# A change to a kernel

A Trainium2 kernel in raw Bass. Each change is traced through the code before it is run; then its result is given, and at the end why.

## The inputs

From the reference program:

~~~python
kernel_name = 'mk_adaln_d2_jaxref_r8_429ca6'
~~~

The reference program's inputs, by name, type and shape:

~~~text
L0_attn_x: float32 [32, 256, 128]
L0_attn_w_q: float32 [128, 128]
L0_attn_w_k: float32 [128, 128]
L0_attn_w_v: float32 [128, 128]
L0_attn_g_q: float32 [8]
L0_attn_g_k: float32 [8]
L0_attn_w_o: float32 [128, 128]
L0_attn_b_o: float32 [128]
L0_attn_gamma: float32 [128]
L0_attn_beta: float32 [128]
L0_ffn_controller: float32 [128, 32, 4]
L0_ffn_f1: float32 [128, 32, 4, 32]
L0_ffn_bias: float32 [32, 4, 32]
L0_ffn_f2: float32 [32, 4, 32, 128]
L0_c: float32 [32, 128]
L0_wmod: float32 [128, 768]
L1_attn_Wq: float32 [128, 128]
L1_attn_bq: float32 [128]
L1_attn_Wk: float32 [128, 128]
L1_attn_bk: float32 [128]
L1_attn_Wv: float32 [128, 128]
L1_attn_bv: float32 [128]
L1_attn_Wo: float32 [128, 128]
L1_attn_bo: float32 [128]
L1_ffn_w1_w: float32 [512, 128]
L1_ffn_w1_s: float32 [512]
L1_ffn_w2_w: float32 [512, 128]
L1_ffn_w2_s: float32 [512]
L1_ffn_h1_w: float32 [512, 512]
L1_ffn_h1_s: float32 [512]
L1_ffn_h2_w: float32 [512, 512]
L1_ffn_h2_s: float32 [512]
L1_ffn_w3_w: float32 [128, 512]
L1_ffn_w3_s: float32 [128]
L1_c: float32 [32, 128]
L1_wmod: float32 [128, 768]
~~~

## The kernel

This version passes the check below. Parts that the changes do not touch are left out, as marked.

~~~python
from contextlib import ExitStack
import numpy as np
import concourse.bass as bass
from concourse import mybir
F32 = mybir.dt.float32
F32R = mybir.dt.float32r
F16 = mybir.dt.float16
BF16 = mybir.dt.bfloat16
I32 = mybir.dt.int32
ALU = mybir.AluOpType
ACT = mybir.ActivationFunctionType
AX = mybir.AxisListType
# ... lines 13 to 17 left out
H = 16
HD = D // H
# ... lines 20 to 228 left out
def attention_0(nc, ctx, dram, sbuf, psum):
# ... lines 230 to 256 left out
    stack = [sb(f"stack{i}", [P, 2, TT * H, 4, HD], F16) for i in range(2)]
# ... lines 258 to 275 left out
    hi_done, lo_done, key_stacked, query_stacked, qT_done, kT_done = map(
        sem, ("hi", "lo", "key_stacked", "query_stacked", "qT", "kT"))
# ... lines 278 to 369 left out
    def part(p, i):
        return stack[p][:, :, :, i, :].rearrange("p k h d -> p (k h) d")
    def normed():
        return qkn[:, :, :, :].rearrange("p k t (h d) -> p (k t h) d", d=HD)
    def run():
        with nc.Block() as block:
# ... lines 376 to 394 left out
            def _(pe):
# ... lines 396 to 420 left out
                def turn_keys(n, p):
                    pe.wait_ge(key_stacked, n + 1)
                    pe.wait_ge(values_done, n + 1)
                    pe.wait_ge(logits_done, up_to(n + 2))
                    for t in range(TT):
                        for g in range(G):
                            last = nc.tensor.transpose(PT16[:, g * T + t * P:g * T + (t + 1) * P],
                                                       stack[p][:, 1, t * H + G * g:t * H + G * (g + 1), :, :].rearrange("p h s d -> p (h s d)"),
                                                       ident16[:, :])
                    last.then_inc(kstack_psum, 1)
                def turn_queries(n, p):
                    pe.wait_ge(kT_done, n + 1)
                    pe.wait_ge(query_stacked, n + 1)
                    for t in range(TT):
                        for g in range(G):
                            last = nc.tensor.transpose(PT16[:, g * T + t * P:g * T + (t + 1) * P],
                                                       stack[p][:, 0, t * H + G * g:t * H + G * (g + 1), :, :].rearrange("p h s d -> p (h s d)"),
# ... lines 438 to 477 left out
                def step(b, p):
                    if isinstance(b, int) and b == -2:
                        pe.wait_ge(wg_done, 2)
                    for pair in range(CHUNKS // 2):
                        if there(b):
                            scores(b, p, 2 * pair)
                            scores(b, p, 2 * pair + 1)
                        if pair == 0:
                            if there(b - 1):
                                heads(b - 1, 1 - p, G - 1)
                            if isinstance(b, int) and b == B:
                                bound_sums(pe)
                            if there(b + 2):
                                project_qk(b + 2)
                            if there(b + 2) or there(b + 1):
                                project_logits_v(b, p)
                        elif there(b):
                            heads(b, p, pair - 1)
                        if pair == 1 and there(b + 1):
                            turn_keys(b + 1, 1 - p)
                        if pair == 2:
                            if there(b + 1):
                                turn_queries(b + 1, 1 - p)
                            if there(b):
                                turn_gates(b, p)
                        if pair == 3:
                            if there(b - 1):
                                project_out(b - 1, 1 - p)
                            if there(b + 3):
                                turn(b + 3)
                every(pe, step)
            @block.scalar
            def _(act):
                def square(n):
                    act.wait_ge(qk_psum, n + 1)
                    wait(act, norm2_done, n)
                    nc.scalar.activation(squares[:, :, :].rearrange("p a d -> p (a d)"), PQ, ACT.Square).then_inc(squares_done, 1)
                def gate(n, p):
                    act.wait_ge(gate_in_done, n + 1)
                    wait(act, gates_done, n)
                    nc.scalar.activation(gate_tanh[:, :, :, :].rearrange("p k t v -> p t k v"),
                                         gate_in[:, :].rearrange("p (t k v) -> p t k v", t=TT, k=2),
                                         ACT.Tanh, scale=0.5 / SPLIT_SCALE).then_inc(gate_tanh_done, 1)
                    wait(act, gates_psum, n - 1)
                    wait(act, values_done, n)
                    act.wait_ge(gate_tanh_done, n + 1)
                    nc.scalar.activation(gate_k[:, :], gate_tanh[:, 1, :, :].rearrange("p t v -> p (t v)"), ACT.Identity,
                                         bias=gate_k_bias, scale=0.375)
                    nc.scalar.activation(gate_q[p][:, :, :].rearrange("p t (v d) -> p (t v) d", d=HD),
                                         gate_tanh[:, 0, :, :].rearrange("p t v -> p (t v)").unsqueeze(2).broadcast_to([P, TT * H, HD]),
                                         ACT.Identity, bias=gate_q_bias, scale=0.1875).then_inc(gates_done, 1)
                def gT_out(n):
                    act.wait_ge(gates_psum, n + 1)
                    wait(act, oT_done, n)
                    nc.scalar.copy(gT[:, :], PG).then_inc(gT_done, 1)
                def prob(b, c):
                    act.wait_ge(scores_ready, b * CHUNKS + (c + 1))
                    wait(act, heads_done, b * G + (c // 2 - 1))
                    nc.scalar.activation(probs[:, c % 4, :, :, 0:T].rearrange("p r k q -> p (r k) q"),
                                         SC[c % 2].rearrange("p (a q) -> p a q", q=T), ACT.Tanh,
                                         bias=tanh_bias, scale=SHARPNESS / SPLIT_SCALE ** 2).then_inc(probs_ready, 1)
                def step(b, p):
                    for c in range(CHUNKS):
                        if there(b):
                            prob(b, c)
                        if c == 0 and there(b + 1):
                            gate(b + 1, 1 - p)
                        if c == 1 and there(b + 2):
                            square(b + 2)
                        if c == 5 and there(b):
                            gT_out(b)
                every(act, step)
            @block.gpsimd
            def _(pool):
                def gate_out(n, p):
                    pool.wait_ge(mod_gate_loaded[p], n * 8 + (16 - 8 * p))
                    wait(pool, projected, n - 1)
                    nc.gpsimd.tensor_tensor(wo_gated[p][:, :], wo[:, :], mod_gate[p][:, 0, :], ALU.mult).then_inc(wo_done, 1)
                    pool.wait_ge(xhat_done, n + 1)
                    nc.gpsimd.tensor_tensor(tiles(n), tiles(n), mod_gate[p][:, 1:2, :].broadcast_to([P, TT, D]),
# ... lines 558 to 566 stand in the diff
                    if fresh:
                        norm_1(pool, b + 3)
                        modulate(pool, b + 3, 1 - p)
                    if there(b):
                        gate_out(b, p)
# ... lines 572 to 578 stand in the diff
            @block.vector
            def _(dve):
                def turned_out(n, p):
                    dve.wait_ge(turned, n + 1)
                    wait(dve, vl_psum, n)
                    nc.vector.tensor_copy(hT[p][:, :], PT[:, 0:T]).then_inc(hT_done, 1)
                    nc.vector.tensor_scalar(xnT[:, :], PT[:, T:2 * T], gammacol[:, :], betacol[:, :], ALU.mult, ALU.add).then_inc(xnT_done, 1)
                def square_sums(n):
                    dve.wait_ge(squares_done, n + 1)
                    wait(dve, newton, n * RSQRT_STEPS)
                    nc.vector.tensor_reduce(norm2[:, :], squares[:, :, :], AX.X, ALU.add).then_inc(norm2_done, 1)
                def newton_step(n, k):
                    if k == 1:
                        dve.wait_ge(norm2_done, n + 1)
                        ins = nc.vector.tensor_scalar(norm2c[:, :], norm2[:, :], NORM_FLOOR, (RSQRT_LEAD * SPLIT_SCALE) ** -2, ALU.max, ALU.mult)
                    else:
                        dve.wait_ge(newton, n * RSQRT_STEPS + (k - 1))
                    if k == 2:
                        ins = nc.vector.tensor_scalar(seed[:, :].bitcast(I32), norm2c[:, :].bitcast(I32), -0.5, RSQRT_MAGIC,
                                                      ALU.mult, ALU.add)
                    if k == 3:
                        ins = nc.vector.tensor_tensor(nw[0][:, :], seed[:, :], seed[:, :], ALU.mult)
                    if k == 4:
                        ins = nc.vector.tensor_tensor(nw[1][:, :], nw[0][:, :], norm2c[:, :], ALU.mult)
                    if k == 5:
                        ins = nc.vector.scalar_tensor_tensor(out=nw[2][:, :], in0=nw[1][:, :], scalar=-10.0 / 3.0, in1=nw[1][:, :],
                                                             op0=ALU.add, op1=ALU.mult)
                    if k == 6:
                        ins = nc.vector.scalar_tensor_tensor(out=nw[3][:, :], in0=nw[2][:, :], scalar=5.0, in1=seed[:, :],
                                                             op0=ALU.add, op1=ALU.mult)
                    if k == 7:
                        ins = nc.vector.tensor_tensor(nw[4][:, :], nw[3][:, :], nw[3][:, :], ALU.mult)
                    if k == 8:
                        ins = nc.vector.scalar_tensor_tensor(out=nw[5][:, :], in0=nw[4][:, :], scalar=-0.5 * RSQRT_LEAD ** 2, in1=norm2c[:, :],
                                                             op0=ALU.mult, op1=ALU.mult)
                    if k == 9:
                        wait(dve, gate_in_done, n)
                        ins = nc.vector.scalar_tensor_tensor(out=rnorm[:, :], in0=nw[5][:, :], scalar=1.5, in1=nw[3][:, :],
                                                             op0=ALU.add, op1=ALU.mult)
                    ins.then_inc(newton, 1)
                def scale(n):
                    dve.wait_ge(newton, n * RSQRT_STEPS + RSQRT_STEPS)
                    wait(dve, lo_done, n)
                    nc.vector.tensor_tensor(qkn[:, :, :, :].rearrange("p k t (h d) -> p t k h d", d=HD),
                                            PQ.rearrange("p (t k h d) -> p t k h d", t=TT, k=2, d=HD),
                                            rnorm[:, :].rearrange("p (t k h) -> p t k h", t=TT, k=2).unsqueeze(4).broadcast_to([P, TT, 2, H, HD]),
                                            ALU.mult).then_inc(qkn_done, 1)
                def split_high(n, p):
                    dve.wait_ge(qkn_done, n + 1)
                    wait(dve, kstack_psum, n - 1)
                    wait(dve, qstack_psum, n - 1)
                    nc.vector.tensor_copy(part(p, 0), normed()).then_inc(hi_done, 1)
# ... lines 631 to 636 stand in the diff
                    nc.vector.tensor_copy(logits[:, :], PL).then_inc(logits_done, 1)
                def gate_sums(n):
                    dve.wait_ge(newton, n * RSQRT_STEPS + RSQRT_STEPS)
                    dve.wait_ge(logits_done, n + 1)
                    wait(dve, gate_tanh_done, n)
                    def by_value(ap):
                        return ap.rearrange("p (a r g) -> p a r g", a=2 * TT, r=G)
                    nc.vector.tensor_tensor(by_value(gate_in[:, :]), by_value(logits[:, :]),
                                            rnorm[:, :].rearrange("p (a g r) -> p a r g", a=2 * TT, r=G), ALU.mult).then_inc(gate_in_done, 1)
                def values(n, p):
                    dve.wait_ge(vl_psum, n + 2)
                    dve.wait_ge(gates_done, n + 1)
                    wait(dve, heads_done, n * G - G)
                    nc.vector.tensor_tensor(vdiag[p], PV.rearrange("p (a r d) -> p a r d", r=G, d=HD),
                                            gate_k[:, :].rearrange("p (a r) -> p a r", r=G).unsqueeze(3).broadcast_to([P, TT * G, G, HD]),
                                            ALU.mult).then_inc(values_done, 1)
                def keys_out(n, p):
                    dve.wait_ge(kstack_psum, n + 1)
                    wait(dve, scores_ready, n * CHUNKS - CHUNKS)
                    nc.vector.tensor_copy(kT[p][:, :, :].rearrange("p g k -> p (g k)"), PT16).then_inc(kT_done, 1)
                def queries_out(n, p):
                    dve.wait_ge(qstack_psum, n + 1)
                    wait(dve, scores_ready, n * CHUNKS - CHUNKS)
                    nc.vector.tensor_copy(qT[p][:, :, :].rearrange("p g k -> p (g k)"), PT16).then_inc(qT_done, 1)
                def heads_out(n):
                    dve.wait_ge(heads_done, n * G + G)
                    dve.wait_ge(gT_done, n + 1)
                    wait(dve, projected, n)
                    nc.vector.scalar_tensor_tensor(out=oT[:, :], in0=PO[:, 0:T], scalar=PO[:, T:UNIT], in1=gT[:, :],
                                                   op0=ALU.add, op1=ALU.mult).then_inc(oT_done, 1)
                def residual(n):
                    dve.wait_ge(projected, n + 1)
                    dve.wait_ge(x_biased, n + 1)
                    nc.vector.tensor_tensor(tiles(n), tiles(n), PP.rearrange("p (t d) -> p t d", t=TT), ALU.add).then_inc(x_done, 1)
                def step(b, p):
                    older, old, new, next_, turns = there(b - 2), there(b - 1), there(b + 1), there(b + 2), there(b + 3)
                    ahead = turns and not (isinstance(b, int) and b == -3)
                    def newton_of(*ks):
                        if next_:
                            for k in ks:
                                newton_step(b + 2, k)
                    if ahead:
                        stats_1(dve, b + 3)
                    if older:
                        residual(b - 2)
                    if ahead:
                        norm_1a(dve, b + 3)
                    if old:
                        heads_out(b - 1)
                    if new:
                        values(b + 1, 1 - p)
                    if next_:
                        logits_out(b + 2)
                    if ahead:
                        norm_1b(dve, b + 3)
                    if next_:
                        square_sums(b + 2)
                    newton_of(1)
                    if new:
                        keys_out(b + 1, 1 - p)
                    newton_of(2)
                    if ahead:
                        stats_2(dve, b + 3, 0)
                    newton_of(3)
                    if ahead:
                        stats_2(dve, b + 3, 1)
                    newton_of(4)
                    if ahead:
                        norm_2a(dve, b + 3)
                    newton_of(5, 6)
                    if new:
                        queries_out(b + 1, 1 - p)
                    newton_of(7, 8, 9)
                    if ahead:
                        norm_2b(dve, b + 3)
                    if next_:
                        scale(b + 2)
                        gate_sums(b + 2)
                    if turns:
                        turned_out(b + 3, 1 - p)
# ... lines 717 to 722 stand in the diff
                dve.wait_ge(wg_done, 1)
                for k in range(2):
                    last = nc.vector.tensor_reduce(wg[:, k, :].rearrange("p (r g) -> p r g", r=G),
                                                   by_gate[:, k, :].rearrange("p (g r d) -> p r g d", g=G, r=G), AX.X, ALU.add)
                last.then_inc(wg_done, 1)
                every(dve, step)
                bound_reduces(dve)
        assert sorted(numbers) == list(range(min(numbers), max(numbers) + 1))
        with nc.Block() as block:
            @block.gpsimd
            def _(pool):
                pool.sem_clear(range(min(numbers), max(numbers) + 1))
    return run, {"load": load, "norm_1": norm_1, "modulate": modulate, "norm_2": norm_2, "stats_1": stats_1, "norm_1a": norm_1a,
                 "norm_1b": norm_1b, "stats_2": stats_2, "norm_2a": norm_2a, "norm_2b": norm_2b}
GT = 32
NE, NS_, NF = 32, 4, 32
SLOTS = NE * NS_
CB_ = 8
NCHUNK = B // CB_
CG = CB_ * T // GT
TG = P // GT
EB = 512 // CG
ROUNDS = NE // EB
HB = 4
def experts_0(nc, ctx, dram, sbuf, psum, following):
    def sem(name):
        return dram["semaphores"].enter_context(nc.semaphore("e_" + name))
    def sb(name, shape, dt=F32):
        return ctx.enter_context(nc.sbuf_tensor("e_" + name, shape, dt))
    X, ident, minus_half, eps = (sbuf[k] for k in ("X", "ident", "minus_half", "eps"))
    ctrl, f1, f2, bias, tie, first_row, piece0 = sbuf["experts"]
    mod_norm = [sb(f"mod_norm{i}", [P, 2, D]) for i in range(HB)]
    gates = sb("gates", [P, CB_, D])
    stats, moments = sb("stats", [P, TT, 6]), sb("moments", [P, TT, 2])
    vareps, rstd = sb("vareps", [P, TT]), sb("rstd", [P, TT])
    centred = sb("centred", [P, TT, D])
    h = [sb(f"h{i}", [P, TT, D]) for i in range(HB)]
    hT_taken = [sb(f"hT_taken{i}", [P, 2 * T]) for i in range(2)]
    best = sb("best", [P, T // GT])
    takenT = sb("takenT", [P, 2 * CB_, T])
    slots = [sb(f"slots{i}", [P, SLOTS * CG]) for i in range(2)]
    inner = [sb(f"inner{i}", [P, EB, CG]) for i in range(2)]
    relued = [sb(f"relued{i}", [P, EB, CG]) for i in range(ROUNDS)]
    givenT = [sb(f"givenT{i}", [P, TG, D]) for i in range(4)]
    delta = [sb(f"delta{i}", [P, TT, D]) for i in range(2)]
    unread = sb("unread", [P, 1])
    pieces = dram["check_pieces"]
    piece = [piece0, sb("piece1", [P, CHECK])]
    piece_r, lost_sums = sb("piece_r", [P, CHECK], F32R), sb("lost_sums", [P, len(pieces)])
    worst, total = sb("worst", [P, 1]), sb("total", [1, 1])
    piece_loaded = [sem(f"piece_loaded{i}") for i in range(2)]
    piece_rounded, piece_compared, piece_summed = map(sem, ("piece_rounded", "piece_compared", "piece_summed"))
    worst_done, worst_turned, total_done = map(sem, ("worst", "worst_turned", "total"))
    tie_parts, part_rows = sb("tie_parts", [P, GT], BF16), sb("part_rows", [P, P], BF16)
    sent = [s[:, :].rearrange("p (s g) -> p s g", g=CG) for s in slots]
    given = [s[:, :].rearrange("p (g s) -> p g s", s=SLOTS) for s in slots]
    bank = [psum[:, 512 * i:512 * (i + 1)] for i in range(8)]
    B_HT, B_TAKEN = bank[0][:, 0:T], bank[0][:, T:2 * T]
    B_SCORE, B_OUT = bank[1][:, 0:T], bank[1][:, T:2 * T]
    B_TURN, B_SLOTS = bank[2:4], bank[4:8]
    w_loaded, mod_loaded, gates_loaded, ties_ready = dram["experts_loaded"], sem("mod_loaded"), sem("gates_loaded"), sem("ties")
    half_psum = sem("half_psum")
    stats_done, moments_done, vareps_done, rstd_done, centred_done, h_done = map(
        sem, ("stats", "moments", "vareps", "rstd", "centred", "h"))
    turned, turned_done, logits_psum, best_done, takenT_done = map(
        sem, ("turned", "turned_done", "logits_psum", "best", "takenT"))
    sent_psum, sent_done, inner_psum, inner_done, relued_done = map(
        sem, ("sent_psum", "sent", "inner_psum", "inner", "relued"))
    given_psum, given_dve, given_act = map(sem, ("given_psum", "given_dve", "given_act"))
    turned_back, givenT_dve, givenT_act, out_psum, delta_done, x_done = map(
        sem, ("turned_back", "givenT_dve", "givenT_act", "out_psum", "delta", "x_done"))
    TB_ = CB_ * TT
    LAG = CB_ + 1
    STEPS = B + LAG + 1
    QUARTERS = range(4, 8)
    PIECE_LAG = 5
    def front(n):
        return 0 <= n < B
    def back(i):
        u = i - LAG
# ... lines 803 to 2066 left out
def ffn_1_opening(nc, ctx, dram, sbuf, psum):
# ... lines 2068 to 2080 left out
    full_done, hi_done, lo_done, psum_done = map(sem, ("full0", "hi0", "lo0", "psum0"))
# ... lines 2082 to 2132 left out
    def low(pool, n):
# ... lines 2134 to 2136 left out
        nc.gpsimd.tensor_tensor(lo[:, 0, :], full[:, 0, :], hi[:, 0, :].bitcast(F32), ALU.subtract).then_inc(lo_done, 1)
# ... lines 2138 to 2153 left out
def ffn_1(nc, ctx, dram, sbuf, psum, split, opening):
# ... lines 2155 to 2173 left out
    hi_done, lo_done = [sem(f"hi{i}") for i in range(4)], [sem(f"lo{i}") for i in range(4)]
# ... lines 2175 to 2188 left out
    def make_low(eng, subtract, layer, n, k):
# ... lines 2190 to 2192 left out
        done = lo_dve if low_on_dve(layer, k) else lo_done
# ... lines 2194 to 2213 left out
    def tensor(pe):
        def value_ready(layer, n, k):
            if split:
                pe.wait_ge(hi_done[layer], n * blocks[layer] + (k + 1))
                pe.wait_ge((lo_dve if low_on_dve(layer, k) else lo_done)[layer], low_count(layer, n, k))
# ... lines 2219 to 2531 left out
def kernel(**inputs):
# ... lines 2533 to 2540 left out
    rope = np.stack([np.concatenate([cos, cos], 1), np.concatenate([-sin, sin], 1)]) * f32(SPLIT_SCALE)
# ... lines 2542 to 2583 left out
~~~

## The check

Each version is built for the chip and then run in the instruction-level simulator with its race detector on. The run must end, and the outputs must be finite and agree with the reference within bounds. A version can fail by a data race, a semaphore race, a deadlock, NaN or inf, wrong values, a read of memory that it has not written, or a refusal by the build. The simulator fills memory that was never written with NaN and refuses most reads of bytes that still belong to an earlier tile.

## Change 1, to the kernel above

~~~diff
--- before.py
+++ after.py
@@ -558,9 +558,8 @@
                                             ALU.add).then_inc(x_biased, 1)
                 def pair_up(dst, src):
                     return nc.gpsimd.tensor_tensor(dst, src, ones16[:, 0:1].unsqueeze(2).unsqueeze(3).broadcast_to([P, TT * H, 2, HD]), ALU.mult)
-                def double(n, p):
+                def double_queries(n, p):
                     pool.wait_ge(lo_done, n + 1)
-                    pair_up(stack[p][:, 1, :, 2:4, :], stack[p][:, 1, :, 0:2, :]).then_inc(key_stacked, 1)
                     pair_up(stack[p][:, 0, :, 3:1:-1, :], stack[p][:, 0, :, 0:2, :]).then_inc(query_stacked, 1)
                 def step(b, p):
                     fresh = there(b + 3) and not (isinstance(b, int) and b == -3)
@@ -572,7 +571,7 @@
                     if fresh:
                         norm_2(pool, b + 3)
                     if there(b + 2):
-                        double(b + 2, p)
+                        double_queries(b + 2, p)
                 nc.gpsimd.memset(ones16[:, :], 1.0).then_inc(ones_set, 1)
                 pool.wait_ge(ones_set, 1)
                 every(pool, step)
@@ -631,6 +630,9 @@
                 def split_low(n, p):
                     dve.wait_ge(hi_done, n + 1)
                     nc.vector.tensor_tensor(part(p, 1), normed(), part(p, 0), ALU.subtract).then_inc(lo_done, 1)
+                def double_keys(n, p):
+                    dve.wait_ge(lo_done, n + 1)
+                    nc.vector.tensor_copy(stack[p][:, 1, :, 2:4, :], stack[p][:, 1, :, 0:2, :]).then_inc(key_stacked, 1)
                 def logits_out(n):
                     dve.wait_ge(vl_psum, n + 1)
                     wait(dve, gate_in_done, n)
@@ -717,6 +719,7 @@
                     if next_:
                         split_high(b + 2, p)
                         split_low(b + 2, p)
+                        double_keys(b + 2, p)
                     if isinstance(b, int) and b == B - 1:
                         bound_squares(dve)
                 nc.vector.tensor_tensor(by_gate[:, :, :], wqk[:, :].rearrange("p (k d) -> p k d", k=2), gqk[:, :, :], ALU.mult).then_inc(wg_done, 1)
~~~

### Trace

1. Hunks in order.
   - Pool: `double` becomes `double_queries`. The pair_up over `stack[p][:, 1, ...]` and its `key_stacked` increment go; the query pair_up and `query_stacked` stay.
   - Pool `step`: the call is renamed, same guard `there(b + 2)`.
   - Vector: a new `double_keys` waits `lo_done >= n + 1`, copies key slots 0:2 of `stack[p]` to slots 2:4, and increments `key_stacked`.
   - Vector `step`: `double_keys(b + 2, p)` is added after `split_low(b + 2, p)` under `next_`.

2. Values and operands. The old product used `ones16`, set by memset to 1.0, so a plain F16 copy gives the same numbers. Both views are [P, TT*H, 2, HD], F16, in SBUF, with three free dims at most and an inner run of 2*HD. Slots 0:2 and 2:4 are disjoint inside each head's row of four. If the copy runs in a 2-port mode, the port halves split over heads, and no written byte is a source byte. The operand is legal and in-place overlap does not arise. `ones16` is still used by the queries.

3. Does the copy see finished source data? Slot 0 comes from `split_high` (`hi_done`), slot 1 from `split_low` (`lo_done`). The Trainium skill's VectorE page says the DRAIN does not make a same-engine read-after-write safe, so a wait or an explicit drain is needed. `dve.wait_ge(lo_done, n + 1)` supplies it for slot 1, and `split_low` itself followed `dve.wait_ge(hi_done, n + 1)` for slot 0. For n=0 the waits are 1 and 1; for n=5 they are 6 and 6. Closed by those two lines.

4. Can the copy overwrite slots 2:4 still being read by the PE? Block n shares `stack[p]` with n-2. `turn_keys(n-2)` ends with `kstack_psum` reaching n-1. `split_high(n, p)` runs `wait(dve, kstack_psum, n - 1)` earlier on the same queue. For n=2 that needs 1, which is block 0's transposes; for n=B-1 it needs B-2. The helper `wait` is left out, but its use with n-1 at n=0 indicates that non-positive counts are vacuous. The copy sits behind this wait.

5. Does the pool collide with it? Pool and Vector now both run after `lo_done = n+1`. Pool reads and writes `stack[p][:, 0, ...]`; Vector touches `stack[p][:, 1, ...]`. Index k is the outermost free dim, so the two byte ranges are separate halves. The shared port can only delay one. Before block n+2 overwrites the query half, `wait(dve, qstack_psum, n - 1)` with that n requires `turn_queries` of the earlier block, which waited `query_stacked`, hence the pool instruction finished.

6. Does the PE get its keys ordered? `turn_keys(n, p)` waits `key_stacked >= n+1` and reads all four slots of half 1. Slots 2:4 come from the incrementing copy; slots 0:1 completed before it through its waits. `turn_queries` waits `query_stacked`, whose pool instruction waited `lo_done`. Both halves are covered.

7. Semaphore ownership. `key_stacked` had one increment per block on Pool and now has one per block on Vector. The Vector queue is in order, so the count remains B, and no second incrementer appears in the printed lines. `lo_done` is still incremented once per block by Vector, with the wait in `double_keys` added on Vector. No different increment can satisfy a wait.

8. Cycle check. At step b=-2, Vector makes block 0 and `key_stacked` reaches 1. At b=-1, PE `turn_keys(0)` needs `key_stacked >= 1` and `values_done >= 1`; Vector calls `values(0)` before `keys_out(0)`, which waits `kstack_psum >= 1`. The key copy it depends on was issued one step earlier. A middle step b=4: `keys_out(5)` needs `key_stacked >= 6`, issued at the end of step 3; then `split_high(6)` waits `kstack_psum >= 5` and `qstack_psum >= 5`, from blocks up to 4, already turned. Last: at b=B-3 block B-1 is copied, and step B-2 turns it. At B-1 `next_` is false and nothing is expected. No cycle.

9. Did another guard lean on the old placement? PT16 may share a bank with PT, read by `turned_out(b + 3)`. `key_stacked` for b+2 is still raised after `turned_out(b + 3)` in Vector order, and the later `turn_keys(b+2)` also waits `values_done` of b+3, raised in the next Vector step. That order survives. `scale` waits `lo_done` for `qkn`, which the copy does not read. Pool's removed code carried no other wait: `lo_done` remains in front of the queries. Lines around `bound_squares` are left out and give no ground for a fault.

10. Weighing. No fault emerged. The riskiest new access is the Vector write to key slots 2:4 of `stack[p]` against the PE transposes of block n-2, closed by `wait(dve, kstack_psum, n - 1)`; the read of the fresh low part is closed by `dve.wait_ge(lo_done, n + 1)`. The forecast is a pass.

Verdict before the run: it passes the check (chance of passing: 95 in 100).

### Result

The version passed the check. It also gave the right result on a Trainium2 chip.

## Why change 1 passed

A near version deadlocked:

~~~text
DeadlockException: Deadlock detected!
simulate(): machine quiescent with 9 timeline(s) still parked — deadlock:
  The program has branches, so an instruction said to be still to come may never run.
  Core 0: PE is stuck at I-379 (EventSemaphore, just before kernel.py:427): a0_key_stacked (Sem161) is 0 and must be >= 1. Nothing found on this core adds to it under that name.
  Core 0: ACT is stuck at I-1709 (Activation, kernel.py:536): a0_scores_ready (Sem168) is 0 and must be >= 1. PE I-410 (Matmult, kernel.py:456) would add 1, but comes 27 instructions after I-379, where PE is stuck; 79 more instructions would add to it.
[cut]
~~~

From that version to this one:

~~~diff
--- before.py
+++ after.py
@@ -631,4 +631,7 @@
                     dve.wait_ge(hi_done, n + 1)
                     nc.vector.tensor_tensor(part(p, 1), normed(), part(p, 0), ALU.subtract).then_inc(lo_done, 1)
+                def double_keys(n, p):
+                    dve.wait_ge(lo_done, n + 1)
+                    nc.vector.tensor_copy(stack[p][:, 1, :, 2:4, :], stack[p][:, 1, :, 0:2, :]).then_inc(key_stacked, 1)
                 def logits_out(n):
                     dve.wait_ge(vl_psum, n + 1)
@@ -717,4 +720,5 @@
                         split_high(b + 2, p)
                         split_low(b + 2, p)
+                        double_keys(b + 2, p)
                     if isinstance(b, int) and b == B - 1:
                         bound_squares(dve)
~~~

The change moves the only producer of `key_stacked` from Pool to Vector. `turn_keys` starts with `pe.wait_ge(key_stacked, n + 1)`, so each block needs one increment. `double_keys`, called as `double_keys(b + 2, p)`, gives it with `.then_inc(key_stacked, 1)`.

The near version lacks both the function and the call, while Pool's key pair_up is already gone. Its message fits: PE is parked with `a0_key_stacked` at 0, needing 1, and "Nothing found on this core adds to it". ACT's wait on `a0_scores_ready` follows, because the Matmult that would add to it comes after the parked PE instruction.

The copy could also have broken on its data. It reads slots 0:2 just after `split_low` wrote slot 1 on the same engine. The skill's VectorE page says the DRAIN does not make such a read safe; `dve.wait_ge(lo_done, n + 1)` does, and `dve.wait_ge(hi_done, n + 1)` before it covers slot 0. Reuse of the buffer is guarded by `wait(dve, kstack_psum, n - 1)` in `split_high`, earlier on the same queue. Pool keeps to the query half, `stack[p][:, 0, ...]`. A version without the `lo_done` wait was not run. The deciding rule, one increment per block for each wait, comes from the code and the message.

The trace in hindsight. The forecast was right. Steps 7 and 8 decided it: one increment of `key_stacked` per block, issued one step before PE needs it (block 0 at b=-2, turned at b=-1; block 5 at step 3, needing 6). Steps 3 and 4 closed the data risks. 

Step 4 inferred the left-out helper `wait` from its use with n-1, and step 9 only supposed that PT16 may share a bank with PT. The pass settles for the simulator that no deadlock or race was reported there; the correct result on the chip was reported separately.

To carry over. When a semaphore's only producer moves to another engine, check that the new one is defined and called once per block before the waiter needs it, and that a wait or an explicit drain orders it after the same-engine write it reads.
